# A change to a kernel

A Trainium2 kernel in raw Bass. Each change is traced through the code before it is run; then its result is given, and at the end why.

## The inputs

From the reference program:

~~~python
kernel_name = 'mk_hybrid_d2_jaxref_r8_e9aa1a'
~~~

The reference program's inputs, by name, type and shape:

~~~text
L0_attn_a_x: float32 [8, 512, 128]
L0_attn_a_Wq: float32 [128, 128]
L0_attn_a_bq: float32 [128]
L0_attn_a_Wk: float32 [128, 128]
L0_attn_a_bk: float32 [128]
L0_attn_a_Wv: float32 [128, 128]
L0_attn_a_bv: float32 [128]
L0_attn_a_Wo: float32 [128, 128]
L0_attn_a_bo: float32 [128]
L0_attn_b_W_qkv: float32 [128, 384]
L0_attn_b_u_qkv: float32 [384]
L0_attn_b_sigma_qkv: float32 [1]
L0_attn_b_W_proj: float32 [128, 128]
L0_attn_b_u_proj: float32 [128]
L0_attn_b_sigma_proj: float32 [1]
L0_ffn_Wr: float32 [128, 8]
L0_ffn_W1: float32 [8, 128, 512]
L0_ffn_W2: float32 [8, 512, 128]
L1_attn_a_norm1_w: float32 [128]
L1_attn_a_norm2_w: float32 [128]
L1_attn_a_g_wq: float32 [128, 128]
L1_attn_a_g_kv_down: float32 [128, 32]
L1_attn_a_g_k_up: float32 [32, 32]
L1_attn_a_g_v_up: float32 [32, 32]
L1_attn_a_g_wo: float32 [128, 128]
L1_attn_a_l_wq: float32 [128, 128]
L1_attn_a_l_wk: float32 [128, 32]
L1_attn_a_l_wv: float32 [128, 32]
L1_attn_a_l_wo: float32 [128, 128]
L1_attn_b_Wu: float32 [256, 128]
L1_attn_b_bu: float32 [256]
L1_attn_b_Wv: float32 [256, 128]
L1_attn_b_bv: float32 [256]
L1_attn_b_Wo: float32 [128, 256]
L1_attn_b_bo: float32 [128]
L1_attn_b_zero: float32 [8, 1]
L1_attn_b_pos: float32 [8, 255]
L1_ffn_qweights: int32 [6, 128, 128]
L1_ffn_scales: float32 [6, 128, 8]
L1_ffn_biases: float32 [6, 128]
L1_ffn_lora_a: float32 [6, 32, 128]
L1_ffn_lora_b: float32 [6, 128, 32]
L1_ffn_ln_gamma: float32 [3, 128]
L1_ffn_ln_beta: float32 [3, 128]
~~~

## The kernel

This version passes the check below. Parts that the changes do not touch are left out, as marked.

~~~python
from contextlib import ExitStack
import numpy as np
import concourse.bass as bass
from concourse import mybir
F32 = mybir.dt.float32
BF16 = mybir.dt.bfloat16
FP16 = mybir.dt.float16
I32 = mybir.dt.int32
U32 = mybir.dt.uint32
ALU = mybir.AluOpType
ACT = mybir.ActivationFunctionType
AX = mybir.AxisListType
P = 128
B, S = 8, 512
T = S // P
# ... lines 16 to 26 left out
        self.sem, self.per, self.lead = sem, per, lead
    def at(self, n, c=None):
        c = self.per if c is None else c
        return n * self.per + (self.lead * self.per + c)
# ... lines 31 to 39 left out
    def at(self, n, p, c=None):
        c = self.per if c is None else c
        return n * (self.per // 2) + (self.lead * self.per + c - p * (self.per // 2))
# ... lines 43 to 50 left out
    def sb(self, name, shape, dt):
        return self.ctx.enter_context(self.nc.sbuf_tensor(f"{self.name}_{name}", shape, dt))
    def counter(self, name, per=1, lead=0):
        self.sems.append(self.ctx.enter_context(self.nc.semaphore(f"{self.name}_{name}")))
        s = Signal(self.sems[-1], per, lead)
        if lead:
            self.credits.append(s)
        return s
# ... lines 59 to 61 left out
        for sem in s.sems if lead else []:
# ... lines 63 to 88 left out
def tiles(n):
    return bass.ds(n * T, T)
def keep_awake(pe, k, o, times, start=True):
    for _ in range(times):
        pe.matmul(o, k.nothing, k.onesb.unsqueeze(1).to_broadcast([P, T, P]), start=start, stop=True, skip_group_check=True)
# ... lines 94 to 103 left out
class Norm:
    PER = {"layer": 2, "rms": 4, "layer_rms": 4}
    def __init__(self, st, res, eps, kind, second=None, second_steps=0, keep=None, out=None):
# ... lines 107 to 122 left out
    def stats(self, dve, n, p):
        steps = Steps(dve, self.stats_done, n)
        for j in range(T):
            ins = dve.bn_stats(self.sums[:, p, j, :], self.res[:, bass.ds(n * T + j, 1), :].rearrange("p a b -> p (a b)"))
        steps.did(ins)
        steps.settle()
        for j in range(T):
            ins = dve.bn_aggr(self.mv[:, p, j, :], self.sums[:, p, j, :])
        steps.did(ins)
        steps.end()
# ... lines 133 to 139 left out
        steps = Steps(pool, self.pool_steps, n)
# ... lines 141 to 158 left out
    def first_out(self, n, p, j):
        if self.keep is None:
            return self.out[:, p, j, :]
        return self.keep[:, bass.ds(n * T + j, 1), :].rearrange("p a b -> p (a b)")
    def apply(self, dve, n, p, free, free_at):
# ... lines 164 to 168 left out
        for j in range(T):
            x = self.res[:, bass.ds(n * T + j, 1), :].rearrange("p a b -> p (a b)")
# ... lines 171 to 183 left out
class Feed:
    def __init__(self, st, k, norm, turned_bank):
        self.norm, self.k, self.bank = norm, k, turned_bank
# ... lines 187 to 189 left out
    def vector(self, dve, n, p):
        self.norm.apply(dve, n, p, self.turned, self.turned.at(n - 2))
        self.norm.stats(dve, n + 1, 1 - p)
# ... lines 193 to 199 left out
    def scalar(self, act, n, p, users, users_at):
        if self.norm.out2 is not None:
            self.norm.apply_second(act, n, p, self.turned, self.turned.at(n - 2))
        act.wait_ge(self.turned.sem, self.turned.at(n))
# ... lines 204 to 210 stand in the diff
    def routed(m):
        return 0 <= m < B - 1
    with Stage(nc, "lin") as st:
        bank = [k.ps[:, i, :] for i in range(8)]
        ps_x, ps_q, ps_kv, ps_sum, ps_out = bank[0], bank[1], k.ps[:, 2:4, :], bank[4], bank[7]
# ... lines 216 to 258 left out
        def _(sp):
            derived.load_first(sp)
# ... lines 261 to 266 stand in the diff
                pool.wait_ge(stats_done.sem, stats_done.at(n))
                need(pool, powered, powered.at(n - 1))
# ... lines 269 to 275 left out
            derived.clear_rows(pool)
            pool.memset(minus_half[:, :], -0.5).then_inc(ones_set.sem, 1)
            pool.wait_ge(ones_set.sem, 1)
            derived.rest_rows(pool)
# ... lines 280 to 284 left out
            derived.wait_first(pool)
# ... lines 286 to 288 left out
            for n in range(2, STEP_COUNT):
                scatters = 2 * T if 0 <= n - 4 < route.full else 0
                if scatters:
                    route.number(pool, n - 4)
                for i in range(scatters // 2):
                    route.scatter(pool, n - 4, i)
                if routed(n - 2):
# ... lines 296 to 301 stand in the diff
                act.wait_ge(powered.sem, powered.at(n))
                need(act, x_turned, x_turned.at(n - 2))
                for j in range(T):
                    ins = act.activation(entry[:, n % 2, j, :], k.x[:, n * T + j, :], ACT.Identity, bias=shift[:, n, j:j + 1],
                                         scale=rstd[:, n, j:j + 1])
                ins.then_inc(normed.sem, 1)
# ... lines 308 to 311 left out
            def exponent_q(n):
                act.wait_ge(q_ready.sem, q_ready.at(n))
                need(act, phi, phi.at(n - 1, 2))
                act.activation(eq[:, :], ps_q, ACT.Exp, bias=k.bq).then_inc(eq_ready.sem, 1)
# ... lines 316 to 322 left out
            def copy_quotients(n):
                act.wait_ge(q_turned.sem, q_turned.at(n))
                need(act, out_ready, out_ready.at(n - 2))
                act.activation(aT[:, n % 2, :], ps_sum, ACT.Copy).then_inc(aT_ready.sem, 1)
            derived.split_rows(act)
            apply(0)
            derived.wait_first(act)
            for n in range(STEP_COUNT):
                if n < B:
                    copy_xT(n)
                if routed(n - 3):
                    route.apply(act, n - 3)
                if n < B:
                    exponent_q(n)
                if routed(n - 4):
                    route.exponent(act, n - 4)
# ... lines 339 to 341 left out
                if n + 1 < B:
                    apply(n + 1)
# ... lines 344 to 350 left out
        def _(pe):
# ... lines 352 to 357 left out
            def project(n):
# ... lines 359 to 362 left out
                pe.matmul(ps_q, k.WqT, xT[:, n % 2, :], start=True, stop=True).then_inc(q_ready.sem, 1)
# ... lines 364 to 369 left out
            def sums(n):
# ... lines 371 to 373 left out
                for j in range(T):
                    ins = pe.matmul(ps_sum[:, 0:QUOT], phik[:, n % 2, j, :], vone[:, n % 2, j, :], start=(j == 0), stop=(j == T - 1))
# ... lines 376 to 382 left out
            def output(n):
                pe.wait_ge(divided.sem, divided.at(n))
                for j in range(T):
                    ins = pe.transpose(ps_sum[:, j * P:(j + 1) * P], quot[:, j, :], k.ident)
# ... lines 387 to 393 left out
            derived.wait_first(pe)
            derived.wait_rows(pe)
            pe.wait_ge(ones_set.sem, 3)
            for n in range(STEP_COUNT):
# ... lines 398 to 403 left out
                if routed(n - 4):
                    route.rank(pe, n - 4, ps_x)
# ... lines 406 to 413 left out
                if routed(n - 3):
                    last = min(n, B - 1)
# ... lines 416 to 421 stand in the diff
                derived.wait_x(dve, n)
                need(dve, stats_done, stats_done.at(n - 1))
                for j in range(T):
                    ins = dve.bn_stats(bn[:, j, :], k.x[:, n * T + j, :])
                ins.then_inc(stats_done.sem, 1)
                dve.wait_ge(stats_done.sem, stats_done.at(n, 1))
                for j in range(T):
                    ins = dve.bn_aggr(mv[:, n, j, :], bn[:, j, :])
                ins.then_inc(stats_done.sem, 1)
            def phi_q(n):
                dve.wait_ge(eq_ready.sem, eq_ready.at(n))
                need(dve, phi, phi.at(n - 1))
                dve.tensor_scalar(rq[:, :], ps_q, k.bq, 0.0, ALU.add, ALU.max).then_inc(phi.sem, 1)
# ... lines 435 to 445 left out
            def mask(n):
                dve.wait_ge(sums_ready.sem, sums_ready.at(n))
                need(dve, numden_ready, numden_ready.at(n - 2))
                dve.tensor_tensor(kvbd[:, n % 2, :], ps_sum[:, 0:QUOT], k.headmask2, ALU.mult).then_inc(masked.sem, 1)
# ... lines 450 to 466 left out
            for n in range(4):
                stats(n)
            derived.wait_first(dve)
            for n in range(STEP_COUNT):
                if 0 <= n - 2 < B:
                    add(n - 2)
                if routed(n - 4):
                    route.read_logits(dve, n - 4, ps_q)
                if n in (1, 2):
                    stats(2 * n + 2)
                    stats(2 * n + 3)
# ... lines 478 to 485 left out
                if routed(n - 4):
                    route.gates(dve, n - 4)
                    route.aim(dve, n - 4, ps_x)
# ... lines 489 to 491 left out
                    phi_k(n)
# ... lines 493 to 500 stand in the diff
REGION = REGION_TILES * P
RING = 12
EXACT = 2 * NT
STEPS = EXACT + E - 1
IDLE = STEPS - EXACT
SORTED_ROWS = E * REGION + IDLE * P
# ... lines 507 to 510 left out
class Routing:
    def __init__(self, st, k, depth, idle, full):
        self.st, self.k, self.depth, self.idle, self.full = st, k, depth, idle, full
        self.sure = full * 2 * T - (E - 1)
        self.row = st.sb("row", [P, depth, T, 2, ROW], F32)
# ... lines 516 to 536 left out
        self.fill = st.sb("fill", [P, E + idle, ROW], F32)
# ... lines 538 to 547 left out
        self.steps = st.counter("route_steps", 13)
        self.ranks_ready = st.counter("ranks_ready")
        self.dest_set = st.counter("dest_set")
        self.scattered = [Signal(k.rows_scattered[p], 2 * T * 16, k.batches_scattered[p]) for p in range(depth)]
        for m in range(B):
# ... lines 553 to 558 stand in the diff
    def early_tiles(self, st):
        self.edge_i = st.sb("edge_i", [1, 2, E], I32)
# ... lines 561 to 572 left out
        self.expert_of = st.sb("expert_of", [1, STEPS], I32)
        self.tile_of = st.sb("tile_of", [1, STEPS], I32)
    def rest_tiles(self, st):
        after = STEPS - self.sure
# ... lines 577 to 599 left out
    def stats(self, dve, m):
        if m > 0:
            dve.wait_ge(self.powered.sem, self.powered.at(m - 1))
        for j in range(T):
            ins = dve.bn_stats(self.bn[:, j, :], self.k.x[:, m * T + j, :])
        ins.then_inc(self.stats_done.sem, 1)
        dve.wait_ge(self.stats_done.sem, self.stats_done.at(m, 1))
        for j in range(T):
            ins = dve.bn_aggr(self.mv[:, j, :], self.bn[:, j, :])
        ins.then_inc(self.stats_done.sem, 1)
        dve.wait_ge(self.stats_done.sem, self.stats_done.at(m, 2))
        dve.tensor_scalar(self.tmp[:, :], self.mv[:, :, 1], 1e-5, None, ALU.add)
        dve.tensor_scalar(self.minus_mean[:, :], self.mv[:, :, 0], -1.0, None, ALU.mult).then_inc(self.stats_done.sem, 1)
# ... lines 613 to 619 left out
    def apply(self, act, m):
        act.wait_ge(self.powered.sem, self.powered.at(m))
        self.gone(act, m - self.depth)
        for j in range(T):
            ins = act.activation(self.row[:, m % self.depth, j, 0, 0:P], self.k.x[:, m * T + j, :], ACT.Identity, bias=self.shift[:, j:j + 1],
                                 scale=self.rstd[:, j:j + 1])
        ins.then_inc(self.normed.sem, 1)
# ... lines 627 to 644 left out
    def read_logits(self, dve, m, bank):
        dve.wait_ge(self.logits_ready.sem, self.logits_ready.at(m))
        if m > 0:
            dve.wait_ge(self.steps.sem, self.steps.at(m - 1))
        dve.tensor_copy(self.logit[:, :, :], bank[:, 0:T * E].rearrange("p (j e) -> p j e", j=T)).then_inc(self.steps.sem, 1)
    def choose(self, dve, m):
        self.choose_best(dve, m)
        self.choose_index(dve, m)
        self.choose_hot(dve, m)
    def choose_best(self, dve, m):
        dve.wait_ge(self.steps.sem, self.steps.at(m, self.LOGIT))
        for j in range(T):
            ins = dve.max(self.best[:, j, :], self.logit[:, j, :])
        ins.then_inc(self.steps.sem, 1)
    def choose_index(self, dve, m):
        dve.wait_ge(self.steps.sem, self.steps.at(m, self.BEST))
        for j in range(T):
            ins = dve.max_index(self.index[:, j, :], self.best[:, j, :], self.logit[:, j, :])
        ins.then_inc(self.steps.sem, 1)
        if m > 0:
            dve.wait_ge(self.e2_ready.sem, self.e2_ready.at(m - 1))
        dve.tensor_tensor(self.gap[:, :], self.best[:, :, 1], self.best[:, :, 0], ALU.subtract).then_inc(self.gap_ready.sem, 1)
    def choose_hot(self, dve, m):
        dve.wait_ge(self.steps.sem, self.steps.at(m, self.INDEX))
        dve.tensor_copy(self.indexf[:, :, :], self.index[:, :, 0:2].rearrange("p j s -> p s j")).then_inc(self.steps.sem, 1)
        dve.wait_ge(self.steps.sem, self.steps.at(m, self.NUMBER))
        iota = self.k.iota.unsqueeze(1).unsqueeze(1).to_broadcast([P, 2, T, E])
        dve.tensor_tensor(self.hot[:, :, :, :], iota, self.indexf[:, :, :].unsqueeze(3).to_broadcast([P, 2, T, E]),
                          ALU.is_equal).then_inc(self.steps.sem, 1)
        dve.wait_ge(self.steps.sem, self.steps.at(m, self.HOT))
        if m > 0:
            dve.wait_ge(self.ranks_ready.sem, self.ranks_ready.at(m - 1))
        dve.tensor_tensor(self.taken[:, 0:T, :], self.hot[:, 0, :, :], self.hot[:, 1, :, :], ALU.add).then_inc(self.steps.sem, 1)
    def exponent(self, act, m):
        act.wait_ge(self.gap_ready.sem, self.gap_ready.at(m))
        if m > 0:
            act.wait_ge(self.steps.sem, self.steps.at(m - 1, self.SECOND_GATE))
        act.activation(self.e2[:, :], self.gap[:, :], ACT.Exp).then_inc(self.e2_ready.sem, 1)
    def gates(self, dve, m):
        dve.wait_ge(self.e2_ready.sem, self.e2_ready.at(m))
        dve.tensor_scalar(self.one_plus[:, :], self.e2[:, :], 1.0, None, ALU.add).then_inc(self.steps.sem, 1)
        dve.wait_ge(self.steps.sem, self.steps.at(m, self.ONE_PLUS))
        self.gone(dve, m - self.depth)
        dve.reciprocal(self.row[:, m % self.depth, :, 0, GATE_COL], self.one_plus[:, :]).then_inc(self.steps.sem, 1)
        dve.wait_ge(self.steps.sem, self.steps.at(m, self.FIRST_GATE))
        dve.tensor_tensor(self.row[:, m % self.depth, :, 1, GATE_COL], self.e2[:, :], self.row[:, m % self.depth, :, 0, GATE_COL], ALU.mult).then_inc(self.steps.sem, 1)
    def rank(self, pe, m, bank):
        o = bank[:, 0:(T + 1) * E].rearrange("p (j e) -> p j e", e=E)
        pe.wait_ge(self.steps.sem, self.steps.at(m, self.TAKEN))
        pe.matmul(o, self.k.before, self.taken[:, :, :], start=True, stop=True)
        for d in range(1, T + 1):
            ins = pe.matmul(o[:, d:T + 1, :], self.k.onesb, self.taken[:, 0:T + 1 - d, :], start=False, stop=True, skip_group_check=True)
        ins.then_inc(self.ranks_ready.sem, 1)
    def aim(self, dve, m, bank):
# ... lines 699 to 711 left out
    def number(self, pool, m):
        pool.wait_ge(self.copied.sem, self.copied.at(m))
        pool.tensor_copy(self.row[:, m % self.depth, :, :, DEST_COL].bitcast(U32), self.k.dests[:, m * T:(m + 1) * T, :]).then_inc(self.dest_set.sem, 1)
    def scatter(self, pool, m, i):
        j, s = divmod(i, 2)
        if i == 0:
            pool.wait_ge(self.dest_set.sem, self.dest_set.at(m))
            pool.wait_ge(self.steps.sem, self.steps.at(m, self.TARGET))
        pool.indirect_dma_start(self.k.sorted_rows, bass.IndirectOffsetOnAxis(self.target[:, m % self.depth, s, j:j + 1], 0),
                                self.row[:, m % self.depth, j, s, :], None).then_inc(self.scattered[m % self.depth].sem, 16)
    def early_table(self, dve):
        placed = self.placed[0:1, self.full % 2, :]
        done, sure = self.early_tabled.sem, self.sure
        dve.wait_ge(self.steps.sem, self.steps.at(self.full - 1, self.PLACED))
# ... lines 726 to 753 left out
        dve.tensor_tensor(self.tile_of[:, 0:sure], self.skip_f[:, :], self.k.steps[0:1, 0:sure], ALU.add).then_inc(done, 1)
        dve.wait_ge(done, 15)
    REST_PARTS = 9
    def rest_table(self, dve, part):
        placed = self.placed[0:1, B % 2, :]
        done, sure, after = self.rest_tabled.sem, self.sure, STEPS - self.sure
# ... lines 760 to 791 left out
        if part == 7:
            dve.wait_ge(done, 12)
            dve.tensor_scalar(self.expert_of[:, sure:STEPS], self.late_expert_f[:, :], float(E - 1), None, ALU.min)
            dve.tensor_reduce(self.late_skip_f[:, :], self.late_skipped[:, :, :], AX.X, ALU.add).then_inc(done, 1)
        if part == 8:
            dve.wait_ge(done, 13)
            dve.scalar_tensor_tensor(self.tile_of[:, sure:STEPS], self.late_skip_f[:, :], self.taken_early[0:1, 0:1], self.k.steps[0:1, 0:after],
                                     ALU.add, ALU.add).then_inc(done, 1)
            dve.wait_ge(done, 14)
    def all_early(self, sp):
# ... lines 802 to 807 stand in the diff
                     self.fill[:, E:E + self.idle, :]).then_inc(self.filled.sem, 16)
    def fill_end(self, eng, e):
# ... lines 810 to 812 left out
        at = eng.value_load(self.fill_at[0:1, e:e + 1], min_val=0, max_val=E * REGION - P)
        eng.dma_start(self.k.sorted_rows[bass.ds(at, P), :], self.fill[:, e, :]).then_inc(self.filled.sem, 16)
# ... lines 815 to 824 left out
                     io["W2"][e].rearrange("(c f) h -> f c h", c=C)).then_inc(loaded.sem, 16)
def experts_routed(nc, k, io, name, route, weights, derived=None):
# ... lines 827 to 833 stand in the diff
        ps_route = (bank[0], bank[2])
# ... lines 835 to 842 stand in the diff
        product = st.sb("product", [P, RING, P], F32)
        sent = [Signal(sem, 16, earlier * len(range(u, STEPS, RING))) for u, sem in enumerate(k.products_sent)]
        turned, rT_ready = st.counter("rows_turned"), st.counter("rT_ready")
        W1_ready, hid_ready = st.counter("W1_ready"), st.counter("hid_ready")
        relu_done, out_ready = st.counter("relu_done"), st.counter("out_ready")
# ... lines 848 to 854 stand in the diff
        def all_sent(eng):
            for s in range(STEPS - RING, STEPS):
# ... lines 857 to 867 stand in the diff
                        route.gone(sp, m)
# ... lines 869 to 882 stand in the diff
                    route.number(pool, m)
                route.scatter(pool, m, i)
            def send(s):
                pool.wait_ge(product_ready.sem, product_ready.at(s))
                pool.indirect_dma_start(k.products, bass.IndirectOffsetOnAxis(rows_in[:, s % RING, DEST_COL:DEST_COL + 1].bitcast(U32), 0),
                                        product[:, s % RING, :], None).then_inc(sent[s % RING].sem, 16)
            scatter()
            route.power(pool, LAST)
            for _ in range(AT_ONCE):
# ... lines 892 to 918 stand in the diff
        def _(pe):
            def turn(s):
                full = rows_loaded[s % RING]
                pe.wait_ge(full.sem, full.at(s // RING))
                need(pe, rT_ready, rT_ready.at(s - 2))
                pe.transpose(ps_turn[s % 2][:, 0:P], rows_in[:, s % RING, 0:P], k.ident).then_inc(turned.sem, 1)
# ... lines 925 to 932 left out
            def project(s):
                e = pe.value_load(expert_of[0:1, s:s + 1], min_val=0, max_val=E - 1)
                pe.wait_ge(relu_done.sem, relu_done.at(s))
                need(pe, product_ready, product_ready.at(s - 2))
                for c in range(C):
                    ins = pe.matmul(ps_out[s % 2][:, 0:P], hid[:, s % 2, c * P:(c + 1) * P],
                                    W2[:, bass.ds(e, 1), c * P:(c + 1) * P].rearrange("f a h -> f (a h)"),
                                    start=(c == 0), stop=(c == C - 1))
                ins.then_inc(out_ready.sem, 1)
            def routed_last(pe):
                pe.wait_ge(route.steps.sem, route.steps.at(LAST, route.PLACED))
            pe.wait_ge(loaded.sem, 16 * (E + 1))
# ... lines 945 to 950 stand in the diff
                    turn(s + 2)
                if s + 1 < STEPS:
                    hidden(s + 1)
# ... lines 954 to 967 stand in the diff
                dve.wait_ge(turned.sem, turned.at(s))
                need(dve, hid_ready, hid_ready.at(s - 2))
                dve.tensor_copy(rT[:, s % 2, :], ps_turn[s % 2][:, 0:P]).then_inc(rT_ready.sem, 1)
            def copy_W1(s):
                e = dve.value_load(expert_of[0:1, s:s + 1], min_val=0, max_val=E - 1)
                dve.tensor_copy(W1_now[:, s % 2, :], W1[:, bass.ds(e, 1), :].rearrange("h a f -> h (a f)")).then_inc(W1_ready.sem, 1)
            def weigh(s):
# ... lines 975 to 981 stand in the diff
                    copy_rows(s + 2)
# ... lines 983 to 1003 stand in the diff
        self.widths = [sum(w for _, _, w in seg) for seg in segs]
        self.last = max(i for i, here in enumerate(pieces) if here)
# ... lines 1006 to 1012 left out
LATENT = Plan(6, [[(0, 0, 512)], [(1, 0, 384)], [(2, 0, 256), (3, 256, 128)]], [512, 384, 512],
# ... lines 1014 to 1017 left out
PT = 4 * sum(LATENT.pitches)
# ... lines 1019 to 1027 left out
def grouped_attention(nc, k, io, entries):
# ... lines 1029 to 1033 left out
    with Stage(nc, "grp") as st:
# ... lines 1035 to 1056 left out
        pt = st.sb("pt", [P, 2, PT], F32)
# ... lines 1058 to 1087 left out
        pv_done = st.counter("pv_done", 4)
# ... lines 1089 to 1124 left out
        def _(pool):
# ... lines 1126 to 1185 left out
            def pad_v(m):
                p = m % 2
                pool.wait_ge(qkv_copied.sem, qkv_copied.at(m))
                need(pool, pv_done, pv_done.at(m - 2))
# ... lines 1190 to 1235 left out
        def _(act):
# ... lines 1237 to 1246 left out
            def drain(m, half):
                act.wait_ge(pv_done.sem, pv_done.at(m, 2 * half + 2))
# ... lines 1249 to 1254 left out
            def exponent(m, c):
                at = plan(m)
                s, r = divmod(c, at.per_slot)
                pair, seg = r % 2, r // 2
                w = at.widths[seg]
                if r == 0:
                    need(act, pv_done, pv_done.at(m, s - 1))
                act.wait_ge(scored.sem, chunks_before(m) + c + 1)
                act.activation(at.pair(pt[:, s % 2, :], pair, seg)[:, :, 0:w], ring[(chunks_before(m) + c) % 2][:, :, 0:w],
                               ACT.Exp, scale=scale).then_inc(exp_done.sem, 1)
# ... lines 1265 to 1269 left out
            for m in range(UNITS2):
                for c in range(plan(m).chunks):
                    exponent(m, c)
# ... lines 1273 to 1281 left out
            entries.apply(act, 0, 0)
            act.activation(entries.table[:, :], k.beta[:, 0:1], ACT.Gelu)
            copy_aT(UNITS2 - 1)
            for e in range(1, entries.NORMED_AHEAD):
                entries.apply(act, e, e)
        @block.tensor
        def _(pe):
# ... lines 1289 to 1349 left out
            def values(m, s, i):
# ... lines 1351 to 1363 left out
                if i == at.last:
                    ins.then_inc(pv_done.sem, 1)
# ... lines 1366 to 1425 left out
            keep_awake(pe, k, ring[0][:, 0, :], 4)
            turn_back(UNITS2 - 1)
            keep_awake(pe, k, ring[0][:, 0, :], 3)
            output(UNITS2 - 1)
            keep_awake(pe, k, ring[0][:, 0, :], 6)
        @block.vector
        def _(dve):
# ... lines 1433 to 1439 left out
            def stats(m, halves_added=0):
# ... lines 1441 to 1458 left out
            def apply(m):
                p = m % 2
                dve.wait_ge(powered.sem, powered.at(m, 2))
                src, to = of(k.x, m), of(h, m)
                for j in range(T):
                    ins = dve.tensor_scalar(to[:, j, :], src[:, j, :], mv[:, p, j, 0:1], rstd[:, p, j:j + 1], ALU.subtract, ALU.mult)
                ins.then_inc(normed.sem, 1)
# ... lines 1466 to 1533 left out
            def drain(m, half):
                dve.wait_ge(pv_done.sem, pv_done.at(m, 2 * half + 2))
# ... lines 1536 to 1559 left out
            def early_entry(e):
                dve.wait_ge(added.sem, added.at(B + e))
                entries.stats(dve, e, e)
            stats(0)
            apply(0)
            stats(1)
            add_back(2, 0)
            add_back(2, 1)
            apply(1)
# ... lines 1569 to 1572 left out
            stats(2, halves_added=2)
            low_parts(0)
            stack(0)
            apply(2)
            stats(3)
# ... lines 1578 to 1582 left out
            for m in range(B):
# ... lines 1584 to 1589 left out
                if m > 0:
                    stats(m + 3, halves_added=int(m < B - 3))
# ... lines 1592 to 1604 left out
                if m + 3 < B:
                    apply(m + 3)
                if m == B - 1:
                    stats(m + 4)
                low_parts(m + 2)
            for m in range(B, UNITS2):
# ... lines 1611 to 1615 left out
                if m + 4 < UNITS2:
                    stats(m + 4)
# ... lines 1618 to 1638 left out
def soft_attention(nc, k, io, route, weights):
# ... lines 1640 to 1653 left out
    with Stage(nc, "soft") as st:
# ... lines 1655 to 1665 left out
        pt = k.arena.rearrange("p (s c) -> p s c", s=2)
# ... lines 1667 to 1675 left out
        bank = [k.ps[:, i, :] for i in range(8)]
# ... lines 1677 to 1703 left out
        pv_done = st.counter("pv_done", 4)
# ... lines 1705 to 1758 left out
        def _(sp):
# ... lines 1760 to 1792 left out
                        for s in range(2):
                            read_products(sp, k, s, q)
# ... lines 1795 to 1800 stand in the diff
                pool.wait_ge(stats_done.sem, stats_done.at(m))
                need(pool, powered, powered.at(m - 1))
# ... lines 1803 to 1838 left out
            for n in range(B):
                for c in range(PASS):
# ... lines 1841 to 1843 left out
                    if n > 2 and c < 10 and c % 2 == 0:
                        route.scatter(pool, n - 3, 3 + c // 2)
                    if n > 1 and c == (16 if n + 1 < B else 8):
                        route.number(pool, n - 2)
                    if 1 < n < B - 1 and c in (18, 20, 22):
                        route.scatter(pool, n - 2, (c - 18) // 2)
                    if n == B - 1 and c > 8 and c % 2 == 1:
                        route.scatter(pool, n - 2, (c - 9) // 2)
# ... lines 1852 to 1858 left out
        def _(act):
# ... lines 1860 to 1870 left out
            def copy_v(m):
                act.wait_ge(v_ready.sem, v_ready.at(m))
                act.wait_ge(pads_set.sem, 3)
                need(act, pv_done, pv_done.at(m - 2))
# ... lines 1875 to 1894 left out
            def exponent(n, c):
                s, pair, seg = weights_of(c)
                w = LATENT.widths[seg]
                if c % LATENT.per_slot == 0:
                    need(act, pv_done, pv_done.at(n, s - 1))
                if n == c == 0:
                    act.wait_ge(early_back.sem, early_back.at(EARLY - 1))
                    act.wait_ge(late_back.sem, late_back.at(B - 1 - EARLY))
                act.wait_ge(weighed.sem, weighed.at(n, c + 1))
                act.activation(LATENT.pair(pt[:, s % 2, :], pair, seg)[:, :, 0:w], ring[second_turn(n, c) % RING3][:, :, 0:w],
                               ACT.Exp, scale=scale).then_inc(exp_done.sem, 1)
            def drain(n, half):
                act.wait_ge(pv_done.sem, pv_done.at(n, 2 * half + 2))
# ... lines 1908 to 1930 left out
            for n in range(B):
                for c in range(PASS):
                    exponent(n, c)
# ... lines 1934 to 1939 left out
                    if c == 5 and n > 1:
                        route.exponent(act, n - 2)
# ... lines 1942 to 1961 left out
                    if c == 22 and n > 0:
                        route.apply(act, n - 1)
# ... lines 1964 to 1970 left out
            route.exponent(act, B - 2)
            copy_aT(B - 1)
        @block.tensor
        def _(pe):
# ... lines 1975 to 2055 left out
            def values(n, s, i):
# ... lines 2057 to 2072 left out
                if i == LATENT.last:
                    ins.then_inc(pv_done.sem, 1)
# ... lines 2075 to 2104 left out
            keep_awake(pe, k, bank[0], 24)
# ... lines 2106 to 2108 left out
            keep_awake(pe, k, bank[0], 28)
# ... lines 2110 to 2113 left out
            keep_awake(pe, k, bank[0], 22)
            for d in range(PASS):
# ... lines 2116 to 2119 left out
                if 3 <= d < 15:
                    keep_awake(pe, k, bank[HALF_B], 2)
                if d >= 16:
                    keep_awake(pe, k, bank[HALF_A], 2)
# ... lines 2124 to 2126 left out
            for n in range(B):
                for c in range(PASS):
                    if c == 15 and 1 < n < B - 1:
                        pe.wait_ge(m_copied.sem, m_copied.at(n + 1, 1))
                        route.rank(pe, n - 2, bank[HALF_A])
                    if c == 7 and n == B - 1:
                        pe.wait_ge(drained.sem, drained.at(n - 1))
                        route.rank(pe, n - 2, bank[HALF_A])
# ... lines 2135 to 2173 left out
            keep_awake(pe, k, bank[1], 3)
            turn_sums(B - 1, 1)
            route.rank(pe, B - 2, bank[0])
            keep_awake(pe, k, bank[1], 3)
            turn_back(B - 1)
            keep_awake(pe, k, bank[1], 3)
            output(B - 1)
            keep_awake(pe, k, bank[1], 4)
        @block.vector
        def _(dve):
# ... lines 2184 to 2189 left out
            def stats(m):
# ... lines 2191 to 2204 left out
            def apply(m):
                dve.wait_ge(powered.sem, powered.at(m))
                need(dve, x_turned, x_turned.at(m - 2))
                for j in range(T):
                    ins = dve.tensor_scalar(entry[:, m % 2, j, :], k.x[:, m * T + j, :], mv[:, m % 2, j, 0:1], rstd[:, m % 2, j:j + 1],
                                            ALU.subtract, ALU.mult)
                ins.then_inc(normed.sem, 1)
# ... lines 2212 to 2250 left out
            stats(0)
            apply(0)
# ... lines 2253 to 2255 left out
            stats(1)
            apply(1)
            add_back(2)
            stats(2)
            rest_part(1, 0)
            rest_part(1, 1)
            apply(2)
            for d in range(PASS):
                maximum(0, d)
                if d == 20:
                    stats(3)
                if d == 13:
                    split_maxima(0, 0)
            for n in range(B):
                for c in range(PASS):
                    if n > 1 and c == 2:
                        route.read_logits(dve, n - 2, bank[HALF_B])
# ... lines 2273 to 2307 left out
            route.read_logits(dve, B - 2, bank[HALF_B])
            route.choose(dve, B - 2)
            divide(B - 1, 1)
            route.gates(dve, B - 2)
            route.aim(dve, B - 2, bank[0])
            add(B - 1)
class Entries:
    DEPTH, AHEAD, NORMED_AHEAD = 4, 4, 3
    def __init__(self, st, k):
        self.st, self.k = st, k
# ... lines 2318 to 2329 left out
    def stats(self, dve, e, b):
        if e > 0:
            dve.wait_ge(self.stats_done.sem, self.stats_done.at(e - 1))
        for j in range(T):
            ins = dve.bn_stats(self.bn[:, j, :], self.k.x[:, b * T + j, :])
        ins.then_inc(self.stats_done.sem, 1)
        dve.wait_ge(self.stats_done.sem, self.stats_done.at(e, 1))
        if e >= self.DEPTH:
            dve.wait_ge(self.powered.sem, self.powered.at(e - self.DEPTH))
        for j in range(T):
            ins = dve.bn_aggr(self.mv[:, e % self.DEPTH, j, :], self.bn[:, j, :])
        ins.then_inc(self.stats_done.sem, 1)
# ... lines 2342 to 2357 left out
    def apply(self, act, e, b):
        i = e % self.DEPTH
        act.wait_ge(self.powered.sem, self.powered.at(e))
        for j in range(T):
            ins = act.activation(self.rows[:, i, j, :], self.k.x[:, b * T + j, :], ACT.Identity, bias=self.shift[:, i, j:j + 1],
                                 scale=self.rstd[:, i, j:j + 1])
        ins.then_inc(self.normed.sem, 1)
def tail(nc, k, out, entries):
# ... lines 2366 to 2401 left out
    with Stage(nc, "tail") as st:
        bank = [k.ps[:, i, :] for i in range(8)]
# ... lines 2404 to 2436 left out
        stats = st.counter("unit_stats", 2)
# ... lines 2438 to 2463 left out
        def _(pool):
# ... lines 2465 to 2468 left out
            def unit_power(i):
                pool.wait_ge(stats.sem, stats.at(i))
# ... lines 2471 to 2519 left out
        def _(act):
            def apply(e, b):
                if e >= entries.DEPTH:
                    act.wait_ge(bank_set.sem, use["in", in_order[e - entries.DEPTH]])
                entries.apply(act, e, b)
# ... lines 2525 to 2556 left out
            for t in range(FIRST, END):
# ... lines 2558 to 2567 left out
                if t + 3 in enters and entry_no[enters[t + 3]] >= entries.NORMED_AHEAD:
                    apply(entry_no[enters[t + 3]], enters[t + 3][1])
# ... lines 2570 to 2574 left out
        def _(pe):
# ... lines 2576 to 2633 left out
            for t in range(FIRST, END):
# ... lines 2635 to 2641 left out
                if unit_at(t + 1):
                    if t < 3:
                        keep_awake(pe, k, ps_uv[0], 3)
# ... lines 2645 to 2660 left out
        def _(dve):
            counts = [0] * FEAT
            def entry_stats(e, f, b):
                if f == 1:
                    dve.wait_ge(bank_read.sem, use["mixed", b])
                entries.stats(dve, e, b)
            def unit_stats(i):
                dve.wait_ge(first_ready.sem, first_ready.at(i))
                need(dve, stats, stats.at(i - 1))
                for j in range(T):
                    ins = dve.bn_stats(sums[:, j, :], ps_y[i % Y][:, j * P:(j + 1) * P])
                ins.then_inc(stats.sem, 1)
                dve.wait_ge(stats.sem, stats.at(i, 1))
# ... lines 2674 to 2676 left out
                ins.then_inc(stats.sem, 1)
# ... lines 2678 to 2748 left out
for _name, _width in [("ident", P), ("WqT", P), ("WkvT", 2 * P), ("WoT", P), ("bq", 1), ("headmask2", P + H), ("Wr", E),
                      ("region", E), ("region_tiles", E), ("not_after", E * E), ("steps", STEPS), ("iota", E),
# ... lines 2751 to 2766 left out
def setup(nc, k, ctx, io):
    def sb(name, shape, dt):
        return ctx.enter_context(nc.sbuf_tensor(name, shape, dt))
    k.x = sb("x", [P, NT, P], F32)
    k.ps = ctx.enter_context(nc.psum_tensor("ps", [P, 8, 512], F32))
# ... lines 2772 to 2777 left out
    k.before = sb("before", [P, P], BF16)[:, :]
    k.expert_layers = 0
    k.rows_scattered = [ctx.enter_context(nc.semaphore(f"rows_scattered{p}")) for p in range(3)]
# ... lines 2781 to 2786 stand in the diff
    k.products = nc.dram_tensor("products", [PRODUCT_ROWS, P], F32, kind="Internal").ap()
    k.Wqkv_s = sb("Wqkv_s", [P, 3 * P], F32)
# ... lines 2789 to 2826 left out
    k.steps = w["steps"]
# ... lines 2828 to 2838 left out
class Derived:
# ... lines 2840 to 2881 left out
        self.steps = st.counter("derived_steps", 16)
# ... lines 2883 to 2924 left out
    def pool_at(self, pool, s):
        if s == 16:
            pool.wait_ge(self.half_set.sem, 1)
            pool.wait_ge(self.steps.sem, 5)
            pool.tensor_tensor(self.rv[:, :], self.vn[:, :], self.minus_half[:, :], ALU.pow).then_inc(self.rooted.sem, 1)
        if s == 22:
            pool.wait_ge(self.steps.sem, 9)
            pool.tensor_tensor(self.rw[:, :], self.ss[:, :], self.minus_half[:, :], ALU.pow).then_inc(self.rooted.sem, 1)
    def scalar_at(self, act, s):
        a = self.ATTENTION
        if s == 33:
            act.wait_ge(self.row_steps.sem, 3)
            act.activation(self.k.rows[0:1, a:ROW_W], self.row[:, a:ROW_W], ACT.Copy).then_inc(self.late_parts.sem, 1)
        if s == 35:
            act.wait_ge(self.row_steps.sem, 4)
            act.activation(self.part[:, a:ROW_W], self.rest[:, 0, a:ROW_W], ACT.Copy).then_inc(self.late_parts.sem, 1)
            act.activation(self.k.rows[32:33, a:ROW_W], self.rest[:, 0, a:ROW_W], ACT.Copy)
        if s == 37:
            act.wait_ge(self.row_steps.sem, 5)
            act.activation(self.k.rows[64:65, a:ROW_W], self.rest[:, 1, a:ROW_W], ACT.Copy).then_inc(self.late_parts.sem, 1)
# ... lines 2945 to 2984 left out
    def vector_at(self, dve, s):
        k, o, steps, products = self.k, self.narrow, self.steps.sem, self.products.sem
# ... lines 2987 to 3070 left out
def hybrid_kernel(nc, io, out, stages=None):
    todo = STAGES if stages is None else stages
    k = Kept()
    with ExitStack() as ctx:
# ... lines 3075 to 3077 left out
        with Stage(nc, "route1") as st:
# ... lines 3079 to 3084 left out
            derived = Derived(st, k, io)
            linear_attention(nc, k, io, route, weights, derived)
            experts_routed(nc, k, io, "moe1", route, weights, derived)
# ... lines 3088 to 3101 left out
def laid_out(i):
# ... lines 3103 to 3135 left out
    packs = {
# ... lines 3137 to 3152 left out
        "not_after": same(np.tril(np.ones((E, E), np.float32))), "steps": same(np.arange(STEPS, dtype=np.float32)),
# ... lines 3154 to 3182 left out
def kernel(**inputs):
# ... lines 3184 to 3189 left out
    for name, a in laid_out(inputs).items():
        a = _np.ascontiguousarray(a)
        arrays[f"in_{name}"] = a
        io[name] = nc.dram_tensor(f"in_{name}", a.shape, _mybir.dt.from_np(a.dtype), kind="ExternalInput").ap()
# ... lines 3194 to 3197 left out
~~~

## The check

Each version is built for the chip and then run in the instruction-level simulator with its race detector on. The run must end, and the outputs must be finite and agree with the reference within bounds. A version can fail by a data race, a semaphore race, a deadlock, NaN or inf, wrong values, a read of memory that it has not written, or a refusal by the build. The simulator fills memory that was never written with NaN and refuses most reads of bytes that still belong to an earlier tile. The race detector takes semaphore waits and drains, with what follows from them, as order. Queue order serves between TensorE's matmuls and transposes, except in the row-tile case below; on another engine it does not order a compute instruction's write after an earlier compute instruction's read, whatever the distance. It also counts as data races, when nothing orders them, two engines on one PSUM bank and 32-partition quadrant, reads included; two matmuls from different row tiles of one tiling mode into one bank and quadrant; and two Pool instructions in which different Q7 cores both read or both write the same 16 partitions, the cores being counted from each operand's start partition. A wait on an engine's compute instruction covers its earlier compute instructions. Most reads of SBUF or PSUM bytes last written under another tensor's name are refused, padding included.

## Change 1, to the kernel above

~~~diff
--- before.py
+++ after.py
@@ -204,7 +204,7 @@
         act.wait_ge(users.sem, users_at)
         act.activation(self.xT[:, p, :], self.bank, ACT.Copy).then_inc(self.xT_ready.sem, 1)
 def linear_attention(nc, k, io, route, weights, derived):
-    STEP_COUNT = B + 3
+    STEP_COUNT = B + 2
     def need(eng, signal, value):
         if value > 0:
             eng.wait_ge(signal.sem, value)
@@ -261,6 +261,7 @@
             load_weights(sp, io, weights.W1, weights.W2, weights.loaded)
             derived.load_rest(sp)
             route.fill_idle(sp)
+            route.fetch_ahead(sp)
         @block.gpsimd
         def _(pool):
             def power(n):
@@ -296,6 +297,9 @@
                     route.power(pool, n - 2)
                 for i in range(scatters // 2, scatters):
                     route.scatter(pool, n - 4, i)
+            route.number(pool, route.full)
+            for i in range(route.scattered_ahead):
+                route.scatter(pool, route.full, i)
         @block.scalar
         def _(act):
             def apply(n):
@@ -416,6 +420,7 @@
                     pe.wait_ge(eq_ready.sem, eq_ready.at(last))
                     pe.wait_ge(phi.sem, phi.at(last, 1))
                     route.gate(pe, n - 3, ps_q)
+            keep_awake(pe, k, ps_sum, 6)
         @block.vector
         def _(dve):
             def stats(n):
@@ -493,8 +498,9 @@
                 if routed(n - 2):
                     dve.wait_ge(added.sem, added.at(n - 2))
                     route.stats(dve, n - 2)
-                if n == route.full + 4:
+                if n == route.full + 3:
                     route.early_table(dve)
+            route.read_logits(dve, B - 2, ps_q)
 ROW = P + 2
 GATE_COL, DEST_COL = P, P + 1
 REGION_TILES = NT + 1
@@ -553,6 +559,9 @@
             k.batches_scattered[m % depth] += 1
         self.ends_set = st.counter("ends_set")
         self.filled = st.counter("filled", 16)
+        self.rows_in = k.rows_in
+        self.rows_loaded = [st.counter(f"rows_loaded{u}", 16) for u in range(RING)]
+        self.scattered_ahead = T if full < B - 2 else 0
         self.early_tabled = st.counter("early_table_steps", self.EARLY_STEPS)
         self.rest_tabled = st.counter("rest_table_steps", self.REST_STEPS)
     EARLY_STEPS, REST_STEPS = 15, 14
@@ -802,6 +811,15 @@
         for m in range(self.full - self.depth, self.full):
             self.gone(sp, m)
         sp.wait_ge(self.early_tabled.sem, self.EARLY_STEPS)
+    FETCHED_AHEAD = 4
+    def fetch(self, sp, s):
+        at = sp.value_load(self.tile_of[0:1, s:s + 1], min_val=0, max_val=SORTED_ROWS // P - 1)
+        tile = self.k.sorted_rows.rearrange("(t p) f -> t p f", p=P)[bass.ds(at, 1)].rearrange("a p f -> (a p) f")
+        sp.dma_start(self.rows_in[:, s % RING, :], tile).then_inc(self.rows_loaded[s % RING].sem, 16)
+    def fetch_ahead(self, sp):
+        self.all_early(sp)
+        for s in range(self.FETCHED_AHEAD):
+            self.fetch(sp, s)
     def fill_idle(self, sp):
         sp.wait_ge(self.set_up.sem, 5)
         sp.dma_start(self.k.sorted_rows[E * REGION:SORTED_ROWS, :].rearrange("(t p) f -> p t f", p=P),
@@ -827,7 +845,9 @@
     earlier, k.expert_layers = k.expert_layers, k.expert_layers + 1
     FULL, SURE = route.full, route.sure
     LAST = B - 1
-    AT_ONCE = 4
+    BATCH6 = FULL < LAST - 1
+    AT_ONCE = 3 if BATCH6 else 4
+    CHOSEN = 6 if BATCH6 else 4
     with Stage(nc, name) as st:
         bank = [k.ps[:, i, :] for i in range(8)]
         ps_turn, ps_hid, ps_out = bank[3:5], bank[5:7], (bank[7], bank[1])
@@ -835,8 +855,7 @@
         W1, W2, loaded = weights.W1, weights.W2, weights.loaded
         route.rest_tiles(st)
         expert_of, tile_of = route.expert_of, route.tile_of
-        rows_in = st.sb("rows_in", [P, RING, ROW], F32)
-        rows_loaded = [st.counter(f"rows_loaded{u}", 16) for u in range(RING)]
+        rows_in, rows_loaded = route.rows_in, route.rows_loaded
         rT = st.sb("rT", [P, 2, P], F32)
         W1_now = st.sb("W1_now", [P, 2, F], F32)
         hid = st.sb("hid", [P, 2, F], F32)
@@ -848,7 +867,6 @@
         product_ready = st.counter("product_ready")
         st.sems += route.st.sems
         block = st.block(drain_pool=False)
-        sorted_tiles = k.sorted_rows.rearrange("(t p) f -> t p f", p=P)
         def need(eng, signal, value):
             if value > 0:
                 eng.wait_ge(signal.sem, value)
@@ -857,11 +875,7 @@
                 eng.wait_ge(sent[s % RING].sem, sent[s % RING].at(s // RING))
         @block.sync
         def _(sp):
-            def fetch(s):
-                at = sp.value_load(tile_of[0:1, s:s + 1], min_val=0, max_val=SORTED_ROWS // P - 1)
-                sp.dma_start(rows_in[:, s % RING, :], sorted_tiles[bass.ds(at, 1)].rearrange("a p f -> (a p) f")).then_inc(rows_loaded[s % RING].sem, 16)
-            route.all_early(sp)
-            for s in range(STEPS):
+            for s in range(route.FETCHED_AHEAD, STEPS):
                 if s == SURE:
                     route.all_filled(sp)
                     for m in range(B - route.depth, B):
@@ -869,14 +883,18 @@
                     sp.wait_ge(route.rest_tabled.sem, route.REST_STEPS)
                 if s >= RING:
                     sp.wait_ge(sent[s % RING].sem, sent[s % RING].at(s // RING - 1))
-                fetch(s)
+                route.fetch(sp, s)
                 if 20 <= s < 20 + E:
                     route.fill_end(sp, s - 20)
             all_sent(sp)
             read_products(sp, k, 0, 0)
         @block.gpsimd
         def _(pool):
-            waiting = [(m, i) for m in range(FULL, B) for i in range(2 * T)]
+            waiting = [(m, i) for m in range(FULL, B) for i in range(2 * T)][route.scattered_ahead:]
+            def may_scatter(s):
+                if BATCH6:
+                    return s % 3 != 1 and s > 4
+                return s % 3 == 2 and (waiting[0][0] < LAST or s > 10)
             def scatter():
                 m, i = waiting.pop(0)
                 if i == 0:
@@ -892,27 +910,30 @@
                 scatter()
             for s in range(STEPS):
                 send(s)
-                if s % 3 != 1 and waiting and (waiting[0][0] < LAST or s > 10):
+                if waiting and may_scatter(s):
                     scatter()
                 if derived:
-                    derived.pool_at(pool, s)
+                    derived.pool_at(pool, s - 3)
         @block.scalar
         def _(act):
             def relu(s):
                 act.wait_ge(hid_ready.sem, hid_ready.at(s))
                 need(act, out_ready, out_ready.at(s - 2))
                 act.activation(hid[:, s % 2, :], ps_hid[s % 2], ACT.Relu).then_inc(relu_done.sem, 1)
-            route.apply(act, LAST)
             for s in range(STEPS):
                 relu(s)
                 if s == 0:
+                    route.apply(act, LAST)
+                if s == 1:
                     route.repeat(act, LAST)
-                if s == 1:
+                if s == 2:
                     route.copy_xT(act, LAST, ps_route[0])
-                if s == 6:
+                if s == 2 and BATCH6:
+                    route.exponent(act, LAST - 1)
+                if s == CHOSEN + 3:
                     route.exponent(act, LAST)
                 if derived:
-                    derived.scalar_at(act, s)
+                    derived.scalar_at(act, s - 3)
             all_sent(act)
             read_products(act, k, 1, 0)
         @block.tensor
@@ -945,6 +966,7 @@
             pe.wait_ge(route.early_tabled.sem, route.EARLY_STEPS)
             turn(0)
             turn(1)
+            keep_awake(pe, k, bank[7], 4)
             hidden(0)
             for s in range(STEPS):
                 if s + 2 < STEPS:
@@ -954,14 +976,18 @@
                 if s == SURE:
                     pe.wait_ge(route.rest_tabled.sem, route.REST_STEPS)
                 project(s)
-                if s == 0:
+                if s == 1:
                     route.turn(pe, LAST, ps_route[0])
-                if s == 2:
+                if s == 2 and BATCH6:
+                    route.rank(pe, LAST - 1, ps_route[1])
+                if s == (5 if BATCH6 else 3):
+                    if BATCH6:
+                        pe.wait_ge(route.steps.sem, route.steps.at(LAST - 1))
                     route.gate(pe, LAST, ps_route[1])
-                if s == 6:
+                if s == CHOSEN + 3:
                     route.rank(pe, LAST, ps_route[0])
                 if derived:
-                    derived.tensor_at(pe, s, routed_last)
+                    derived.tensor_at(pe, s - 3, routed_last)
         @block.vector
         def _(dve):
             def copy_rows(s):
@@ -975,7 +1001,6 @@
                 dve.wait_ge(out_ready.sem, out_ready.at(s))
                 dve.tensor_scalar(product[:, s % RING, :], ps_out[s % 2][:, 0:P], rows_in[:, s % RING, GATE_COL:GATE_COL + 1], None,
                                   ALU.mult).then_inc(product_ready.sem, 1)
-            route.stats(dve, LAST)
             dve.wait_ge(loaded.sem, 16 * (E + 1))
             for s in range(-2, STEPS):
                 if s + 2 < STEPS:
@@ -983,21 +1008,32 @@
                     copy_W1(s + 2)
                 if s >= 0:
                     weigh(s)
-                if s == 3:
+                if s == -1:
+                    route.stats(dve, LAST)
+                if BATCH6:
+                    if s == 0:
+                        route.choose_best(dve, LAST - 1)
+                        route.choose_index(dve, LAST - 1)
+                    if s == 1:
+                        route.choose_hot(dve, LAST - 1)
+                    if s == 3:
+                        route.gates(dve, LAST - 1)
+                    if s == 4:
+                        route.aim(dve, LAST - 1, ps_route[1])
+                if s == CHOSEN:
                     route.read_logits(dve, LAST, ps_route[1])
                     route.choose_best(dve, LAST)
-                if s == 4:
+                if s == CHOSEN + 1:
                     route.choose_index(dve, LAST)
-                if s == 5:
+                if s == CHOSEN + 2:
                     route.choose_hot(dve, LAST)
-                if s == 8:
+                if s == CHOSEN + 5:
                     route.gates(dve, LAST)
-                if s == 9:
                     route.aim(dve, LAST, ps_route[0])
-                if 11 <= s < 11 + route.REST_PARTS:
-                    route.rest_table(dve, s - 11)
+                if CHOSEN + 7 <= s < CHOSEN + 7 + route.REST_PARTS:
+                    route.rest_table(dve, s - CHOSEN - 7)
                 if derived:
-                    derived.vector_at(dve, s)
+                    derived.vector_at(dve, s - 3)
 class Plan:
     def __init__(self, per_slot, segs, pitches, pieces):
         self.per_slot, self.chunks, self.segs, self.pitches, self.pieces = per_slot, 4 * per_slot, segs, pitches, pieces
@@ -1795,6 +1831,7 @@
             sp.wait_ge(weighed.sem, weighed.at(B - 2))
             sp.wait_ge(m_rows[1].sem, m_rows[1].at(B - 1))
             load_weights(sp, io, weights.W1, weights.W2, weights.loaded)
+            route.fetch_ahead(sp)
         @block.gpsimd
         def _(pool):
             def power(m):
@@ -2781,6 +2818,7 @@
     k.batches_scattered = [0, 0, 0]
     k.came_back = [ctx.enter_context(nc.semaphore(f"came_back{q}")) for q in range(len(BACK))]
     k.arena = sb("arena", [P, 2 * PT], F32)[:, :]
+    k.rows_in = k.arena[:, 2 * PT - RING * ROW:2 * PT].rearrange("p (u f) -> p u f", u=RING)
     k.back = k.arena[:, 0:2 * NT * P].rearrange("p (s t f) -> p s t f", s=2, t=NT)
     k.products_sent = [ctx.enter_context(nc.semaphore(f"products_sent{u}")) for u in range(RING)]
     k.sorted_rows = nc.dram_tensor("sorted_rows", [SORTED_ROWS, ROW], F32, kind="Internal").ap()
~~~

### Trace

**Step 1, the hunks in order.**
- `linear_attention`: `STEP_COUNT` 11 becomes 10. SP gains `route.fetch_ahead(sp)`. Pool gains `number` and `scattered_ahead` scatters of batch `full`. PE gains `keep_awake` on `ps_sum` (bank 4). DVE runs `early_table` at `full + 3` and gains `read_logits(B - 2)` from `ps_q` (bank 1).
- `Routing`: `rows_in` comes from `k`, and 12 `rows_loaded` semaphores move here; `scattered_ahead`, `fetch` and `fetch_ahead` are new.
- `experts_routed`: `BATCH6`, `AT_ONCE`, `CHOSEN`; SP starts at tile 4; scatters are re-timed; batch-7 work moves; batch 6 gets choose, rank, gates and aim here; `keep_awake` on bank 7; derived work runs 3 steps later.
- `soft_attention`: SP ends with `route.fetch_ahead(sp)`.
- `setup`: `k.rows_in` is the last `RING * ROW` columns of `k.arena`.

**Step 2, which batches linear still covers.** n now runs 0..9. `add(n - 2)` reaches image 7. `routed(n - 3)` reaches 6, so its normalised rows and logits exist. `routed(n - 4)` reaches 5. Batch 6 must be chosen later, which `BATCH6` does only for `FULL < 6`. The Routing constructor call is left out. The code is coherent with full = 5 here: the scatter loop takes batches 0..4 (n = 4..8), `aim(4)` precedes `early_table` at n = 8, and `aim(5)` at n = 9 precedes the four added scatters. Those wait on `dest_set.at(5)` and TARGET of 5. `read_logits(6)` waits `logits_ready.at(6)`, raised by the gate at n = 9.

**Step 3, PSUM at the end of linear.** Can gate(6) overwrite `ps_q` before logits 5 are read? In trip 9 PE runs `rank(5)` first, which waits TAKEN of 5, later than `read_logits(5)` on DVE. That wait closes it. `keep_awake` writes `ps_sum`, whose last reader is `copy_quotients(7)`. The output matmul using `aT` must wait for `aT_ready`; those lines are left out, as is the writer of `k.nothing`, so neither is judged. The six matmuls disturb no open group here, since none is open in `ps_sum` at that point.

**Step 4, batch 6 in the experts stage (full = 5).** DVE: choose best and index at s = 0, hot at 1, gates at 3, aim at 4. ACT: `exponent(6)` at s = 2 waits `gap_ready` from DVE s = 0. PE: `rank(6)` at s = 2 waits TAKEN from DVE s = 1. DVE s = 1 needs `turn(3)` and `project(1)`, both issued in PE trip 1. PE s = 5 waits `steps.at(6)`, all 13 steps, raised by aim at DVE s = 4, before gate(7) overwrites bank 2. No cycle, and bank 2 is ordered.

**Step 5, batch 7 and the scatters.** `stats(7)` runs at s = -1 and Pool's `power(7)` comes before `send(0)`; ACT applies after `relu(0)`. Logits are read at s = 6, TAKEN is raised at 8, rank and exponent run at 9, gates and aim at 11, the rest table at 13..21. Pool: 4 scatters ahead plus 1 + 3 finish batch 5. Batch 6 goes at s = 5, 6, 8, 9, 11, 12, 14, 15, and batch 7 at 17..27. With E = 8 (inferred), `SURE` = 40 - 7 = 33, so SP's wait there is met after tile 27 is sent.
For full = 6: batch 6 ends at s = 8 and batch 7 runs 11..32, below 41. Both end in time.

**Step 6, the moved semaphores.** `rows_loaded[u].at(s // RING)` is unchanged: 16 for s < 12. Tiles 0..3 raise semaphores 0..3 in the earlier stage, and SP resumes at 4. `st.sems += route.st.sems` still includes them. Nothing increments twice.

**Step 7, the arena placement.** ROW = 130 and RING = 12, so 1560 columns. `LATENT.pitches` is [512, 384, 512], so PT = 4 × 1408 = 5632 and 2·PT = 11264. `k.rows_in` covers 9704..11263. `k.back` covers 0..8191, so `read_products` does not touch it. All views belong to one tensor, so no foreign-name refusal arises.

**Step 8, the same columns in soft.** `pt = k.arena.rearrange("p (s c) -> p s c", s=2)`, so slot 1 is columns 5632..11263. Tiles 0..3 fill 9704..10223, offsets 4072..4591 in slot 1. Are those padding? With segments outermost, segment 2 begins at 3584 with pitch 512 and width 384, giving live 4096..4479. With pairs outermost, pair 1 starts at 2816 and its segment 1 at 3840, covering the range. With single rows outermost, 1408 each, rows at 2816 and 4224 cover it. Every plausible layout holds live weights there.

**Step 9, what orders the fetch after the last use of slot 1.** In image 7, slots 1 and 3 both use `pt[:, 1, :]`. `exponent(7, c)` for c = 18..23 writes slot 3, and PE's `values(7, 3, i)` reads it up to `pv_done.at(7, 4)`. SP's waits before the new fetches are `weighed.at(B - 2)`, `m_rows[1]` at B - 1, then in `all_early` `gone` for the last early batches and `early_tabled` = 15. None is `pv_done`.
Could `gone(5)` imply it? The last scatter of batch 5 is issued in Pool trip n = 7, c = 23. Pool's other waits in that trip are left out, but waiting for a score or exponential would not cover the later PE reads.
Could `early_tabled` imply it? The call in soft is not printed. The printed DVE tail has `read_logits(6)`, `choose`, and only then `divide(B - 1, 1)`, the consumer of the second half; no early table follows. The table is thus made before DVE needs that half, and its inputs come from `aim(5)`, whose rank is at c = 7. Nothing printed makes it wait for slot 3's values.

**Step 10, the consequence.** A DMA issued by SP writes columns that ACT writes and PE reads, with no semaphore path from `pv_done`. Formerly the fetch sat in the experts stage, after soft's block, with its own `rows_in`; both protections went. Wrong sums or rows could follow, but the overlap itself is a data race. In linear no printed line uses the arena, so the same call looks safe there.

**Step 11, weighing.** The schedules of batches 6 and 7 hold, with no deadlock visible. The fault carrying the verdict is `route.fetch_ahead(sp)` in soft, writing `k.arena` 9704..10223 while image 7's attention weights live there. The unseen place of `early_table` leaves some doubt. The forecast is a race report in the soft stage.

Verdict before the run: it fails with a data race (chance of passing: 23 in 100).

### Result

The version failed with a data race.

~~~text
RaceCondition: Single-core race (core 0)
WRITE(arena) without proper synchronization with prior op READ(arena) which is PE instruction #3381, but this WRITE is only synchronized with PE instructions through #3367. The current op is SDMA packets on HWDGE queue of SP (qSPDynamicHW) engines 0,1,2,3,4,5,6,7,8,9,10,11,12,13,14,15 (#340 on engine 0).
Prior Instruction I-13773 :  PE Matmult out=[dt.float32@ps_set+134912:[[4096, 32], [1, 256]]] in=[dt.float32@arena_set+9728:[[11264, 128], [1, 256]], dt.float32@soft_vpad_set+3744:[[4096, 128], [1, 32]]] start_tensor_calc=False stop_tensor_calc=True tile_size=(128, 32) tile_position=(0, 32) 
Current Instruction I-9060 :  SP DMACopy out=[dt.float32@arena_set+9704:[[11264, 128], [1, 130]], R64[SP_bcreg0_lo:SP_bcreg0_hi]] in=[dt.float32@sorted_rows_set:R[SP_tmp_9058][[130, 128], [1, 130]], R64[SP_bcreg0_lo:SP_bcreg0_hi]] queue=qSPDynamicHW mode=Copy oob_is_err=True cce_op=AluOpType.bypass single_packet=False ant_dge_precooked=True  update:S[route2_rows_loaded0]+=16
~~~

## Trying a fix

Steps 8 to 10 found this. The WRITE is tile 0's `fetch` at arena 9704 (`route2_rows_loaded0`); the READ is PE #3381 at 9728, beyond the covered #3367. SP needs the final `pv_done` count before its first fetch; a wait after `load_weights` leaves the weight loads early.

~~~diff
--- before.py
+++ after.py
@@ -1832,4 +1832,5 @@
             sp.wait_ge(m_rows[1].sem, m_rows[1].at(B - 1))
             load_weights(sp, io, weights.W1, weights.W2, weights.loaded)
+            sp.wait_ge(pv_done.sem, pv_done.at(B - 1))
             route.fetch_ahead(sp)
         @block.gpsimd
~~~

The count is 4 * B = 32, raised after the last value matmul of slot 3 in image 7. It covers every earlier PE read of the arena, and the exponentials those reads waited for. The fetches are the last printed SP work in soft, so no cycle is likely. The risk is a fault in the second experts stage or the tail, which the race hid; their printed schedules hold. Chance of passing: 86 in 100.

The patched version passed the check.

The run confirms that waiting for the last `pv_done` count ends the race, and that the second experts stage and the tail pass behind it; the patched version was not run on a chip. The matmuls of `values` and the wait before them are left out, so that the count covers the arena reads and the exponentials behind them was inferred; the passing run agrees with it. The patch cures the fault. It gives up overlapping these four fetches with the last image's value matmuls, and keeps the fetch in soft. Linear's call needs no such wait at any printed line.

## Why change 1 failed

The deciding rule comes from the Trainium skill's architecture overview: engines run independently, and only semaphores order them. A wait that shows the fetched rows to be ready need not cover the last reader of the place they land in. Before the change, `rows_in` was its own tensor and was filled in the experts stage, after soft's block. A chip is exposed too: the DMA can replace weights that PE has yet to read. Whether it does so in a given run depends on timing (not run).

The trace in hindsight. Step 9 decided it, with steps 7 and 8 supplying the columns; the real cause was reached. One detail is off. Step 8 says of single rows outermost that "rows at 2816 and 4224 cover it". In that layout 4096..4223 is pitch padding, though the rest of the range is live. The message points to segments outermost: its read starts at offset 4096 = 3584 + 512 in slot 1, the second row of segment 2, and is 256 columns wide.

Step 9's "The table is thus made before DVE needs that half" rested on an unprinted call; the message confirms only that SP's waits fall short of the read. Step 2's full = 5 in linear and step 5's E = 8 were inferred. That the blamed read belongs to image 7 is likely, not printed. The patched version's pass bears out step 11's view that the later schedules hold, and shows no second fault.

To carry over. When a prefetch moves into an earlier stage and its buffer becomes a view of that stage's scratch, compute the shared columns and require that the prefetch be ordered after their last reader and writer, by a wait on these or on something that follows them, not merely after the data to be fetched.
